# A change to a kernel

A Trainium2 kernel in raw Bass. Each change is traced through the code before it is run; then its result is given, and at the end why.

## The inputs

The reference program's inputs, by name, type and shape:

~~~text
L0_attn_hidden_states: float32 [1, 2048, 128]
L0_attn_Wi: float32 [128, 128]
L0_attn_Wg: float32 [128, 128]
L0_attn_Wo: float32 [128, 128]
L0_attn_A_diag: float32 [128]
L0_attn_B_param: float32 [128, 128, 2]
L0_attn_C_param: float32 [128, 128, 2]
L0_attn_D: float32 [128]
L0_attn_dt: float32 [128]
L0_attn_norm_weight: float32 [128]
L0_ffn_Wg: float32 [128, 128]
L0_ffn_bg: float32 [128]
L0_ffn_We: float32 [8, 128, 128]
L0_ffn_be: float32 [8, 128]
L1_attn_W_qkv: float32 [128, 384]
L1_attn_b_qkv: float32 [384]
L1_attn_W_o: float32 [128, 128]
L1_attn_b_o: float32 [128]
L1_ffn_Wqkv: float32 [6, 128, 3072]
L1_ffn_q_scale: float32 [6, 64]
L1_ffn_k_scale: float32 [6, 64]
L1_ffn_Wo: float32 [6, 1024, 128]
L1_ffn_ln_g: float32 [6, 128]
L1_ffn_ln_b: float32 [6, 128]
L1_ffn_W1: float32 [6, 128, 682]
L1_ffn_b1: float32 [6, 682]
L1_ffn_W2: float32 [6, 341, 128]
L1_ffn_b2: float32 [6, 128]
~~~

## The kernel

This version passes the check below. Parts that the changes do not touch are left out, as marked.

~~~python
import concourse.bass as bass
import concourse.mybir as mybir
from contextlib import ExitStack
fp32, bf16, u32 = mybir.dt.float32, mybir.dt.bfloat16, mybir.dt.uint32
ACT = mybir.ActivationFunctionType
ALU = mybir.AluOpType
AX = mybir.AxisListType
P = 128
T = 2048
TILES = T // P
BT = 512
BLOCKS = T // BT
DEPTH = 6
HEADS, DH = 16, 64
INNER = HEADS * DH
GROUPS = 4
GW = 4 * DH
WINDOW = 32
PREV = WINDOW
QC = 64
KC = QC + PREV
# ... lines 22 to 26 left out
KPROD = 8 * len(PRODUCTS)
CONSTS = (("ident", P), ("ones32", P), ("ones_mean", P), ("mask", 2 * 4 * KC), ("causal", 2 * P), ("iota8", 8),
# ... lines 29 to 35 left out
def normalise_and_transpose(nc, r, sem, k, to, to_first):
    with nc.Block() as block:
        @block.vector
        def _(dve):
# ... lines 40 to 47 left out
            for t in range(TILES):
                dve.tensor_scalar(r.x_norm[:, t, :], r.x[:, t, :], r.moments[:, t, 0:1], r.rstd[:, t:t + 1],
                                  ALU.subtract, ALU.mult).then_inc(sem.x_normed, 1)
        @block.scalar
        def _(act):
            act.wait_ge(sem.aggregated, (k + 1) * TILES)
            act.activation(r.std[:, :], r.moments[:, :, 1], ACT.Sqrt, bias=r.eps[:, 0:1]).then_inc(sem.std_ready, 1)
            for q in range(TILES // 4):
                act.wait_ge(sem.x_transposed, k * 4 + q + 1)
                act.copy(to[:, to_first + q * BT:to_first + (q + 1) * BT], r.banks[q][:, :]).then_inc(sem.x_copied, 1)
        @block.tensor
        def _(pe):
            for t in range(TILES):
                pe.wait_ge(sem.x_normed, k * TILES + t + 1)
                mm = pe.transpose(r.banks[t // 4][:, (t % 4) * P:(t % 4 + 1) * P], r.x_norm[:, t, :], r.ident[:, :])
                if t % 4 == 3:
                    mm.then_inc(sem.x_transposed, 1)
def oscillators(nc, r, sem):
# ... lines 66 to 68 left out
    with nc.Block() as block:
# ... lines 70 to 79 left out
        def _(pool):
            pool.wait_ge(sem.coefs_ready, 6)
            k = 0
            for s in range(r.N_POW - 1):
                m = r.powers[:, s, :]
                nxt = r.powers[:, s + 1, :]
                pool.tensor_tensor(r.pw_tmp[:, 0:1], m[:, 2:3], m[:, 3:4], ALU.mult).then_inc(sem.powered, 1)
                pool.tensor_tensor(r.pw_tmp[:, 1:2], m[:, 0:1], m[:, 1:2], ALU.add).then_inc(sem.powered, 1)
                pool.tensor_tensor(r.pw_tmp[:, 2:4], m[:, 0:2], m[:, 0:2], ALU.mult).then_inc(sem.powered, 1)
# ... lines 89 to 91 left out
                pool.tensor_scalar(nxt[:, 2:4], m[:, 2:4], r.pw_tmp[:, 1:2], None, ALU.mult).then_inc(sem.powered, 1)
# ... lines 93 to 95 left out
        def _(pe):
            pe.wait_ge(sem.wA_loaded, 80)
            for i in range(3):
                mm = pe.transpose(banks[4][:, i * P:(i + 1) * P], r.wA[:, i, :], r.ident[:, :])
            mm.then_inc(sem.wA_turned, 1)
            pe.wait_ge(sem.bc_split, 4)
            for i in range(4):
                mm = pe.transpose(banks[5][:, i * P:(i + 1) * P], r.bc[:, i, :], r.ident[:, :])
            mm.then_inc(sem.wA_turned, 1)
# ... lines 105 to 172 left out
        def _(dve):
# ... lines 174 to 183 left out
            link(dve.tensor_scalar(ct[:, 2:3], ca[:, 0:1], 0.0, co[:, 2:3], ALU.max, ALU.mult))
            link(dve.tensor_scalar(ct[:, 3:4], ct[:, 2:3], co[:, 2:3], 1.0, ALU.mult, ALU.add))
            link(dve.reciprocal(co[:, 0:1], ct[:, 3:4]))
            dve.tensor_scalar(co[:, 3:4], co[:, 0:1], co[:, 2:3], None, ALU.mult).then_inc(sem.coefs_ready, 1)
            dve.tensor_scalar(co[:, 1:2], ct[:, 2:3], co[:, 0:1], -1.0, ALU.mult, ALU.mult).then_inc(sem.coefs_ready, 1)
            dve.tensor_copy(r.powers[:, 0, 0:1], co[:, 0:1]).then_inc(sem.coefs_ready, 1)
            dve.tensor_copy(r.powers[:, 0, 1:2], co[:, 0:1]).then_inc(sem.coefs_ready, 1)
            dve.tensor_scalar(r.powers[:, 0, 2:3], ct[:, 2:3], co[:, 0:1], -1.0, ALU.mult, ALU.mult).then_inc(sem.coefs_ready, 1)
            dve.tensor_scalar(r.powers[:, 0, 3:4], co[:, 0:1], co[:, 2:3], None, ALU.mult).then_inc(sem.coefs_ready, 1)
            dve.tensor_scalar(r.diag_d[:, :], r.ident[:, :], ca[:, 2:3], None, ALU.mult).then_inc(sem.diag_ready, 1)
# ... lines 194 to 202 left out
            def run(z, y, counter, keep):
                with dve.Fori(0, ST // 4) as j4:
                    for i in range(4):
# ... lines 206 to 209 left out
                        dve.scalar_tensor_tensor(r.drive[:, :, :], y_old, co[:, 1:2], now, ALU.mult, ALU.add).then_inc(counter, 1)
                        dve.wait_ge(counter, done + 1)
                        dve.scalar_tensor_tensor(z, z, co[:, 0:1], r.drive[:, :, :], ALU.mult, ALU.add).then_inc(counter, 1)
                        dve.wait_ge(counter, done + 2)
                        dve.scalar_tensor_tensor(y, z, co[:, 2:3], y_old, ALU.mult, ALU.add).then_inc(counter, 1)
# ... lines 215 to 223 left out
            for s in range(r.LOG_CH):
# ... lines 225 to 229 left out
                dve.scalar_tensor_tensor(dst[:, 0, :, d:CH], zs, g[:, 0:1], src[:, 0, :, d:CH], ALU.mult, ALU.add).then_inc(sem.doubled, 1)
                dve.scalar_tensor_tensor(dst[:, 1, :, d:CH], zs, g[:, 3:4], src[:, 1, :, d:CH], ALU.mult, ALU.add).then_inc(sem.doubled, 1)
                k2 += 3
                dve.wait_ge(sem.doubled, k2)
                dve.scalar_tensor_tensor(dst[:, 0, :, d:CH], ysrc, g[:, 2:3], dst[:, 0, :, d:CH], ALU.mult, ALU.add).then_inc(sem.doubled, 1)
                dve.scalar_tensor_tensor(dst[:, 1, :, d:CH], ysrc, g[:, 1:2], dst[:, 1, :, d:CH], ALU.mult, ALU.add).then_inc(sem.doubled, 1)
# ... lines 236 to 244 left out
            for t in range(TILES + 2):
                if t < TILES:
# ... lines 247 to 249 left out
                    dve.tensor_tensor(r.silu[:, :], banks[t % 4][:, P:2 * P], r.sig[:, t % 2, :], ALU.mult).then_inc(sem.silu_ready, 1)
                    dve.wait_ge(sem.silu_ready, t + 1)
                    dve.tensor_tensor(r.gated[:, t % 2, :], banks[t % 4][:, 0:P], r.silu[:, :], ALU.mult).then_inc(sem.o_gated, 1)
# ... lines 253 to 256 left out
    with nc.Block() as block:
# ... lines 258 to 261 left out
        def _(dve):
# ... lines 263 to 265 left out
            for t in range(TILES):
                dve.scalar_tensor_tensor(r.x[:, t, :], r.a_out[:, t, :], r.rstd[:, t:t + 1], r.x[:, t, :], ALU.mult, ALU.add)
def experts(nc, r, sem):
    hT, banks = r.hT, r.banks
    with nc.Block() as block:
# ... lines 271 to 277 left out
        def _(pe):
            pe.wait_ge(sem.wB_loaded, 64)
            for t in range(TILES):
# ... lines 281 to 288 left out
                for h in range(2):
                    bank = banks[2 + 2 * (t % 2) + h]
                    pe.matmul(bank[:, :], hT[:, tok], r.wexp[:, 4 * h:4 * h + 4, :].rearrange("p e f -> p (e f)"), start=True, stop=False)
                    mm = pe.matmul(bank[:, :], r.ones_row[0:1, :], r.row_be[0:1, h * BT:(h + 1) * BT], start=False, stop=True)
                mm.then_inc(sem.experts_made, 1)
        @block.vector
        def _(dve):
            for t in range(TILES + 1):
                if t < TILES:
# ... lines 298 to 303 left out
                    dve.tensor_scalar(r.top_neg[:, p, :], r.top8[:, p, 0:1], -1.0, None, ALU.mult).then_inc(sem.top_neg, 1)
# ... lines 305 to 315 left out
                    dve.tensor_scalar(r.select[:, p, :], r.iota8[:, :], r.expert_f[:, p, :], r.top_p[:, p, :], ALU.is_equal, ALU.mult
# ... lines 317 to 342 left out
def causal_projections(nc, r, sem):
    hT, banks = r.hT, r.banks
    with nc.Block() as block:
# ... lines 346 to 360 left out
        def _(pe):
# ... lines 362 to 366 left out
            for t in range(TILES):
# ... lines 368 to 371 left out
                mm = pe.matmul(bank[:, (t % 4) * P:(t % 4 + 1) * P], r.ones_row[0:1, :], r.row_bv[0:1, :], start=False, stop=True)
                if t % 4 == 3:
                    mm.then_inc(sem.vC_made, 1)
        @block.vector
        def _(dve):
            dve.wait_ge(sem.wC_loaded, 96)
            for s in range(2):
                for b in range(BLOCKS):
                    dve.wait_ge(sem.qkC_made, s * BLOCKS + b + 1)
                    dve.tensor_scalar(r.qkf[:, s, b * BT:(b + 1) * BT], banks[4 * s + b][:, :], r.cols_bqk[:, s:s + 1],
                                      8 ** -0.5 if s == 0 else 1.0, ALU.add, ALU.mult).then_inc(sem.qkC_read, 1)
# ... lines 383 to 412 left out
def causal_attention(nc, r, sem):
# ... lines 414 to 421 left out
    def at(n, per_group, k):
        return n * per_group + (k + PRIMED)
    def first_query(b, kt):
        return max(0, kt - 4 * b) * P
    with nc.Block() as block:
        @block.sync
        def _(sp):
            def load(m):
                heads = bass.ds(m * NH, NH)
                for s, to in ((0, r.q_next), (1, r.k_next)):
                    sp.dma_start(to[0:KPROD, :, :], r.d_stack[s, heads].rearrange("h i d t -> (i d) h t")).then_inc(sem.stack_loaded, 16)
# ... lines 433 to 444 left out
        def _(pe):
            def maxima(m, i):
# ... lines 447 to 454 left out
                mm = pe.matmul(bank[:, 0:keys], r.q_next[0:KPROD, a, qt * P:(qt + 1) * P], r.k_next[0:KPROD, a, kb * BT:kb * BT + keys],
                               start=True, stop=not diag, skip_group_check=True)
                if diag:
                    mm = pe.matmul(bank[:, keys - P:keys], r.ident_bf[:, :], r.causal_bf[:, 0, :], start=False, stop=True, skip_group_check=True)
                mm.then_inc(sem.max_scored, 1)
# ... lines 460 to 464 left out
            def weights(n, i):
# ... lines 466 to 471 left out
                for h in range(2):
# ... lines 473 to 475 left out
                    mm = pe.matmul(bank[:, q0:BT], r.k_now[0:KPROD + 3, a, kt * P:(kt + 1) * P], r.q_now[0:KPROD + 3, a, b * BT + q0:(b + 1) * BT],
                                   start=True, stop=not diag, skip_group_check=True)
                    if diag:
                        mm = pe.matmul(bank[:, q0:q0 + P], r.ident_bf[:, :], r.causal_bf[:, 1, :], start=False, stop=True, skip_group_check=True)
                mm.then_inc(sem.weights_scored, 1)
            def values(n, i):
# ... lines 482 to 486 left out
                for h in range(2):
                    a = 2 * pair + h
                    mm = pe.matmul(acc[32 * a:32 * a + 32, q0:BT], r.v_now[:, kt, a, :], r.weights[:, i % 2, h, q0:BT],
                                   start=kt == 0, stop=kt == 4 * b + 3, skip_group_check=True)
                mm.then_inc(sem.valued, 1)
            def turn_outputs(n, b):
                pe.wait_ge(sem.acc_copied, at(n, BLOCKS, b + 1))
                pe.wait_ge(sem.outputs_taken, at(n, BLOCKS, b))
                for j in range(4):
                    mm = pe.transpose(misc[:, j * P:(j + 1) * P], r.acc_sb[:, j * P:(j + 1) * P], r.ident[:, :])
                mm.then_inc(sem.outputs_turned, 1)
# ... lines 498 to 539 left out
        def _(dve):
# ... lines 541 to 545 left out
            def finish_maxima(m):
# ... lines 547 to 550 left out
                dve.tensor_scalar(r.neg_max_c[:, 0:NH * TILES], r.max_c[:, :], -1.0, None, ALU.mult).then_inc(sem.max_ready_c, 1)
# ... lines 552 to 573 left out
            def take_outputs(n, b):
# ... lines 575 to 578 left out
                for j in range(4):
                    o = dve.tensor_tensor(r.attn_tok[:, 4 * b + j, bass.ds(n * 4 * 8, 32)].rearrange("p (a d) -> p a d", d=8),
                                          v[:, j, :, 0:8], r.inv_den[:, j, :].unsqueeze(2).to_broadcast([P, NH, 8]), ALU.mult)
# ... lines 582 to 622 left out
                    pe.matmul(banks[2 + u % 2][:, 0:P], r.aC_T[:, u % 2, :], r.woC[:, :], start=True, stop=False)
                    pe.matmul(banks[2 + u % 2][:, 0:P], r.ones_row[0:1, :], r.row_bo[0:1, :], start=False, stop=True).then_inc(sem.c_out, 1)
        @block.scalar
        def _(act):
            for t in range(TILES):
                act.wait_ge(sem.aC_turned, t + 1)
                if t >= 2:
                    act.wait_ge(sem.c_out, t - 1)
                act.copy(r.aC_T[:, t % 2, :], banks[t % 2][:, 0:P]).then_inc(sem.aC_copied, 1)
        @block.vector
        def _(dve):
            for t in range(TILES):
                dve.wait_ge(sem.c_out, t + 1)
                dve.tensor_tensor(r.x[:, t, :], r.x[:, t, :], banks[2 + t % 2][:, 0:P], ALU.add).then_inc(sem.c_added, 1)
def windowed_attention(nc, L, r, sem):
    ys, raw_q, raw_k, squares = r.ys, r.raw_q, r.raw_k, r.squares
    work, scores, pt_ps, out_ps = r.work_ps, r.scores_ps, r.pt_ps, r.out_ps
    def at(n, per_block, b, k):
        return n * (BLOCKS * per_block) + (b * per_block + k + PRIMED)
    PLACED = 16 * 12
    def exists(c, last):
        return c < BLOCKS or not last
    def run(engine, heads):
        first_blocks, _ = heads(L * GROUPS, 0, False)
        first_blocks()
        with engine.Fori(0, GROUPS - 1) as g:
            _, step = heads(L * GROUPS + g, g, False)
            for b in range(BLOCKS):
                step(b)
        _, step = heads(L * GROUPS + (GROUPS - 1), GROUPS - 1, True)
        for b in range(BLOCKS):
            step(b)
# ... lines 655 to 668 stand in the diff
        def _(sp):
            base = r.d_tab.rearrange("p (a n) -> p a n", a=4)
            for twice in range(2):
                sp.dma_start(r.tab_q[:, 2 * twice:2 * twice + 2, :], base[:, 0:2, PREV:]).then_inc(sem.tables_loaded, 16)
                sp.dma_start(r.tab_k[:, 2 * twice:2 * twice + 2, :], base[:, 2:4, :]).then_inc(sem.tables_loaded, 16)
            lay = bass.ds(L, 1)
            sp.dma_start(r.wo[:, :, :], r.d_wo[lay].rearrange("l (c p) n -> p (l c) n", p=P)).then_inc(sem.ffn_loaded, 16)
            sp.dma_start(r.w1[:, :], r.d_w1[lay].rearrange("l p n -> p (l n)")).then_inc(sem.ffn_loaded, 16)
            sp.dma_start(r.w2[:, 0:2, :], r.d_w2[lay, 0:2 * P].rearrange("l (c p) n -> p (l c) n", p=P)).then_inc(sem.ffn_loaded, 16)
            sp.dma_start(r.w2[0:INNER2 - 2 * P, 2, :], r.d_w2[lay, 2 * P:INNER2].rearrange("l p n -> p (l n)")).then_inc(sem.ffn_loaded, 16)
            def load_weights(n, g):
                sp.wait_ge(sem.weights_copied, n * 3 + PRIMED)
                for s in range(3):
                    sp.dma_start(r.w_stage[:, s, :],
                                 r.d_wqkv[lay, :, bass.ds(g * GW + s * INNER, GW)].rearrange("l p n -> p (l n)")
                                 ).then_inc(sem.weights_loaded, 16)
            load_weights(L * GROUPS, 0)
            place_heads(sp, L * GROUPS, 0)
            with sp.Fori(0, GROUPS - 1) as g:
                n = L * GROUPS + g
                load_weights(n + 1, g + 1)
                for b in range(BLOCKS):
                    place_heads(sp, n, b + 1)
            for b in range(BLOCKS - 1):
                place_heads(sp, L * GROUPS + (GROUPS - 1), b + 1)
        @block.tensor
        def _(pe):
            def heads(n, g, last):
                def project(c):
                    tokens = slice(PREV + c % BLOCKS * BT, PREV + (c % BLOCKS + 1) * BT)
                    if c % BLOCKS == 0:
                        pe.wait_ge(sem.weights_copied, (n + c // BLOCKS) * 3 + (2 + PRIMED))
                    for u in range(4):
                        if u < 2:
                            pe.wait_ge(sem.norm_read, at(n, 2, c, 0))
                        else:
# ... lines 705 to 726 stand in the diff
                            pe.wait_ge(sem.qk_read, at(n, 4, b, s + 3))
                        else:
                            pe.wait_ge(sem.v_read, at(n, 4, b - 1, s + 3))
                        pe.wait_ge(sem.squares_summed, at(n, 2, b, s + 1))
                        pe.matmul(work[s][:, :], r.ones32[:, :], squares[:, 2 * s, :], start=True, stop=True
                                  ).then_inc(sem.norm_made, 1)
                def score(b):
                    pe.wait_ge(sem.placed, at(n, PLACED, b, PLACED))
                    for u in range(4):
                        hp, jh = u // 2, u % 2
                        bank = scores[u]
                        pe.matmul(bank[:, 0:4 * KC], r.ident_bf[:, :], r.mask_bf[:, 0 if b == 0 and jh == 0 else 1, :],
                                  start=True, stop=False, skip_group_check=True)
                        for jj in range(2):
                            for odd in range(2):
                                c = 4 * jh + 2 * jj + odd
                                mm = pe.matmul(bank[64 * odd:64 * odd + 64, jj * 2 * KC:(jj + 1) * 2 * KC],
                                               r.q_pair[:, hp, c * QC:(c + 1) * QC],
                                               r.k_pair[:, hp, :, c * QC:c * QC + KC],
                                               start=False, stop=True, skip_group_check=True)
                        mm.then_inc(sem.scored, 1)
                def turn(b, a):
                    pe.wait_ge(sem.normalised, at(n, 4, b, a + 1))
                    if b or a:
                        pe.wait_ge(sem.turned_copied, at(n, 4, b, a))
                    else:
                        pe.wait_ge(sem.turned_copied, at(n, 4, 0, 0))
                    for j in range(4):
                        mm = pe.transpose(pt_ps[0:KC, j * P:(j + 1) * P], r.probs[:, a, j * KC:(j + 1) * KC], r.ident[:, :])
                    mm.then_inc(sem.turned, 1)
                def attend(b, a):
                    pe.wait_ge(sem.turned_copied, at(n, 4, b, a + 1))
                    if a % 2 == 0:
                        pe.wait_ge(sem.out_copied, at(n, 2, b, a // 2))
                    hp, jh = a // 2, a % 2
                    for jj in range(2):
                        for odd in range(2):
                            c = 4 * jh + 2 * jj + odd
                            for hh in range(2):
                                first = (2 * jj + hh) * P + odd * QC
                                head = 2 * hp + hh
                                mm = pe.matmul(out_ps[64 * hh:64 * hh + 64, c * QC:(c + 1) * QC],
                                               r.v_win[0:KC, b % 2, c, head * DH:(head + 1) * DH],
                                               r.turned_sb[0:KC, a % 2, first:first + QC],
                                               start=True, stop=True)
                    mm.then_inc(sem.attended, 1)
                def first_blocks():
# ... lines 774 to 794 stand in the diff
        def _(act):
            act.preload_act_table_set("natural_log_exp_and_others")
            def heads(n, g, last):
                def copy_raw(b, u):
                    if u == 0:
                        act.wait_ge(sem.multiplied, at(n, 8, b, 0))
                        act.wait_ge(sem.tail_copied, at(n, 1, b, 0))
                    act.wait_ge(sem.qk_made, at(n, 4, b, u + 1))
                    to = raw_q[:, u, :] if u < 2 else raw_k[:, u - 2, PREV:]
                    act.copy(to, work[u % 2][:, :]).then_inc(sem.qk_read, 1)
                def square(b, u):
                    act.wait_ge(sem.qk_read, at(n, 4, b, u + 1))
                    src = raw_q[:, u, :] if u < 2 else raw_k[:, u - 2, PREV:]
                    act.activation(squares[:, u, :], src, ACT.Square).then_inc(sem.squared, 1)
                def copy_v(b, v):
                    act.wait_ge(sem.v_made, at(n, 4, b, v + 1))
                    act.copy(r.v_win[0:KC, b % 2, 2 * v:2 * v + 2, :].rearrange("p c n -> p (c n)"),
                             work[v % 2][0:KC, :]).then_inc(sem.v_read, 1)
                def inverse_norms(b):
                    act.wait_ge(sem.rotated, at(n, 4, b, 0))
                    act.wait_ge(sem.norm_tail_copied, at(n, 1, b, 0))
                    to = (r.inv_q[:, :], r.inv_k[:, PREV:])
                    for s in range(2):
                        act.wait_ge(sem.norm_made, at(n, 2, b, s + 1))
                        act.activation(to[s], work[s][:, :], ACT.Ln, bias=r.tiny[:, 0:1],
                                       scale=float(2 ** 20)).then_inc(sem.norm_read, 1)
                    for s in range(2):
                        act.wait_ge(sem.norm_read, at(n, 2, b, s + 1))
                        act.activation(to[s], to[s], ACT.Exp, bias=r.half_shift[:, 0:1], scale=-0.5
                                       ).then_inc(sem.inverted_norms, 1)
                def exponentials(b, a):
                    act.wait_ge(sem.neg_max_ready, at(n, 4, b, a + 1))
                    for j in range(4):
                        e = act.activation(r.probs[:, a, j * KC:(j + 1) * KC], scores[a][:, j * KC:(j + 1) * KC], ACT.Exp,
                                           bias=r.neg_max[:, a, j:j + 1], scale=QK_SCALE,
                                           accum_out=r.sums[:, a, j:j + 1])
                    e.then_inc(sem.exponentiated, 1)
                def copy_out(b, pair):
                    act.wait_ge(sem.attended, at(n, 4, b, 2 * pair + 2))
                    act.copy(r.attn[:, bass.ds(g * 2 + pair, 1), b * BT:(b + 1) * BT].rearrange("p c n -> p (c n)"),
                             out_ps[:, :]).then_inc(sem.out_copied, 1)
                def first_blocks():
                    for u in range(4):
                        copy_raw(0, u)
                    for u in range(4):
                        square(0, u)
                    inverse_norms(0)
                    for u in range(4):
                        copy_raw(1, u)
                    for v in range(4):
                        copy_v(0, v)
                    for u in range(4):
                        square(1, u)
                    inverse_norms(1)
                def step(b):
                    for a in range(4):
                        exponentials(b, a)
                        if exists(b + 2, last):
                            copy_raw(b + 2, a)
                    if exists(b + 2, last):
                        for u in range(4):
                            square(b + 2, u)
                    if exists(b + 1, last):
                        for v in range(4):
                            copy_v(b + 1, v)
                    copy_out(b, 0)
                    if exists(b + 2, last):
                        inverse_norms(b + 2)
                    copy_out(b, 1)
                return first_blocks, step
            run(act, heads)
        @block.vector
        def _(dve):
            dve.memset(raw_k[:, :, 0:PREV], 0.0).then_inc(sem.tables_ready, 1)
            dve.memset(r.inv_k[:, 0:PREV], 0.0).then_inc(sem.tables_ready, 1)
            dve.memset(r.k_pair[:, :, :, :], 0.0).then_inc(sem.tables_ready, 1)
            lay = bass.ds(L, 1)
            dve.wait_ge(sem.tables_loaded, L * 64 + 64)
            for s, col in enumerate((0, 1, 1, 0)):
                dve.tensor_scalar(r.tab_q[:, s, :], r.tab_q[:, s, :], r.qk_scale[:, lay, col], None, ALU.mult
                                  ).then_inc(sem.tables_ready, 1)
                dve.tensor_scalar(r.tab_k[:, s, :], r.tab_k[:, s, :], r.qk_scale[:, lay, 2 + col], None, ALU.mult
                                  ).then_inc(sem.tables_ready, 1)
            dve.wait_ge(sem.tables_ready, L * 11 + 11)
            def heads(n, g, last):
                def take_weights(m):
                    dve.wait_ge(sem.weights_loaded, m * 48 + 48)
                    dve.wait_ge(sem.qk_read, at(m, 4, 0, 0))
                    for s in range(2):
                        dve.tensor_copy(r.w_qk[:, 2 * s:2 * s + 2, :].rearrange("p h (a d) -> p h a d", a=4),
                                        r.w_stage[:, s, :].rearrange("p (a h d) -> p h a d", a=4, h=2)
                                        ).then_inc(sem.weights_copied, 1)
                def take_v_weights(m):
                    dve.wait_ge(sem.v_read, at(m, 4, 0, 0))
                    dve.tensor_copy(r.w_v[:, :], r.w_stage[:, 2, :]).then_inc(sem.weights_copied, 1)
                def multiply(b, steps):
                    for step in steps:
                        s, plane = step % 4, (0, 1, 1, 0)[step % 4]
                        if step == 0:
                            dve.wait_ge(sem.summed, at(n, 4, b, 0))
                            dve.wait_ge(sem.rotated, at(n, 4, b, 0))
                        if step < 4:
                            dve.wait_ge(sem.qk_read, at(n, 4, b, plane + 1))
                            dve.tensor_tensor(r.prod_q[:, s, :], raw_q[:, plane, :], r.tab_q[:, s, :], ALU.mult
                                              ).then_inc(sem.multiplied, 1)
                        else:
                            if step == 4:
                                dve.wait_ge(sem.tail_copied, at(n, 1, b, 0))
                            dve.wait_ge(sem.qk_read, at(n, 4, b, plane + 3))
                            dve.tensor_tensor(r.prod_k[:, s, :], raw_k[:, plane, :], r.tab_k[:, s, :], ALU.mult
                                              ).then_inc(sem.multiplied, 1)
                def finish_rotation(b, half):
                    if half == 0:
# ... lines 908 to 921 stand in the diff
                                      AX.X, ALU.max).then_inc(sem.max_ready, 1)
                    dve.wait_ge(sem.max_ready, at(n, 4, b, a + 1))
                    dve.tensor_scalar(r.neg_max[:, a, :], r.row_max[:, a, :], -QK_SCALE, None, ALU.mult
                                      ).then_inc(sem.neg_max_ready, 1)
                def invert_sums(b, a):
                    dve.wait_ge(sem.exponentiated, at(n, 4, b, a + 1))
                    dve.reciprocal(r.inv_sums[:, a, :], r.sums[:, a, :]).then_inc(sem.sums_inverted, 1)
                def copy_turned(b, a):
                    dve.wait_ge(sem.turned, at(n, 4, b, a + 1))
                    if a >= 2:
                        dve.wait_ge(sem.attended, at(n, 4, b, a - 1))
                    else:
                        dve.wait_ge(sem.attended, at(n, 4, b, 0))
                    dve.tensor_copy(r.turned_sb[0:KC, a % 2, :], pt_ps[0:KC, :]).then_inc(sem.turned_copied, 1)
                def first_blocks():
                    take_weights(n)
                    take_v_weights(n)
                    multiply(0, range(8))
                    for half in range(4):
# ... lines 941 to 959 stand in the diff
                        take_v_weights(n + 1)
                return first_blocks, step
            run(dve, heads)
        @block.gpsimd
        def _(pool):
            def heads(n, g, last):
                def sum_products(b):
                    for x, prod in enumerate((r.prod_q, r.prod_k)):
                        for half, op in ((0, ALU.subtract), (1, ALU.add)):
                            pool.wait_ge(sem.multiplied, at(n, 8, b, 4 * x + 2 * half + 2))
                            pool.tensor_tensor(prod[:, 2 * half, :], prod[:, 2 * half, :], prod[:, 2 * half + 1, :], op
                                               ).then_inc(sem.summed, 1)
                def sum_squares(b):
                    for s in range(2):
                        pool.wait_ge(sem.squared, at(n, 4, b, 2 * s + 2))
                        pool.tensor_tensor(squares[:, 2 * s, :], squares[:, 2 * s, :], squares[:, 2 * s + 1, :], ALU.add
                                           ).then_inc(sem.squares_summed, 1)
                def copy_tail(b):
                    pool.wait_ge(sem.multiplied, at(n, 8, b, 8))
                    pool.wait_ge(sem.qk_read, at(n, 4, b, 4))
                    tail = raw_k[:, :, BT:BT + PREV]
                    pool.tensor_tensor(raw_k[:, :, 0:PREV], tail, r.zeros[:, :, :], ALU.add).then_inc(sem.tail_copied, 1)
                def copy_norm_tail(b):
                    pool.wait_ge(sem.inverted_norms, at(n, 2, b, 2))
                    pool.wait_ge(sem.rotated, at(n, 4, b, 4))
                    tail = r.inv_k[:, BT:BT + PREV]
                    pool.tensor_tensor(r.inv_k[:, 0:PREV], tail, r.zeros[:, 0, :], ALU.add).then_inc(sem.norm_tail_copied, 1)
                def normalise(b, a):
                    pool.wait_ge(sem.sums_inverted, at(n, 4, b, a + 1))
                    probs = r.probs[:, a, :].rearrange("p (j k) -> p j k", j=4)
                    pool.tensor_tensor(probs, probs, r.inv_sums[:, a, :].unsqueeze(2).to_broadcast([P, 4, KC]), ALU.mult
                                       ).then_inc(sem.normalised, 1)
# ... lines 992 to 999 left out
                def step(b):
                    for a in range(4):
                        normalise(b, a)
                    if exists(b + 1, last):
                        copy_norm_tail(b + 1)
                    if exists(b + 2, last):
# ... lines 1006 to 1010 left out
def output_and_ffn(nc, L, r, sem):
# ... lines 1012 to 1015 left out
    def at(per_block, b, k):
        return L * (BLOCKS * per_block) + (b * per_block + k + PRIMED)
    with nc.Block() as block:
# ... lines 1019 to 1027 left out
        def down(pe, b):
# ... lines 1029 to 1031 left out
            for m, (first, size) in enumerate(MID):
                mm = pe.matmul(banks[6][:, :], r.w2[0:size, m, :], r.inner[0:size, b % 2, m, :], start=m == 0, stop=m == 2)
            mm.then_inc(sem.ffn_made, 1)
        @block.tensor
        def _(pe):
            pe.wait_ge(sem.ffn_loaded, L * 64 + 64)
            for b in range(BLOCKS):
# ... lines 1039 to 1041 left out
                for c in range(8):
                    mm = pe.matmul(banks[b % 2][:, :], r.wo[:, c, :], r.attn[:, c, cols], start=c == 0, stop=c == 7)
                mm.then_inc(sem.projected_out, 1)
# ... lines 1045 to 1047 left out
            for b in range(BLOCKS):
# ... lines 1049 to 1053 left out
                for m, (first, size) in enumerate(MID):
                    for gate in (1, 0):
# ... lines 1056 to 1058 left out
                        elif b >= 1:
                            pe.wait_ge(sem.gate_applied, at(3, b, m - 2))
                        bank = banks[2 * m + gate]
                        pe.matmul(bank[0:size, :], r.w1[:, gate * INNER2 + first:gate * INNER2 + first + size],
# ... lines 1063 to 1072 left out
        def _(dve):
            for b in range(BLOCKS + 1):
# ... lines 1075 to 1087 left out
                if b >= 1:
                    c = b - 1
                    dve.wait_ge(sem.inverse_std, at(1, c, 1))
                    dve.tensor_tensor(r.scaled[:, c % 2, :], r.centred[:, c % 2, :], r.inv_std[:, :], ALU.mult).then_inc(sem.scaled, 1)
                    dve.wait_ge(sem.scaled, at(1, c, 1))
                    dve.tensor_scalar(r.normed[:, c, :], r.scaled[:, c % 2, :], r.ln_gb[:, lay, 0], r.ln_gb[:, lay, 1],
                                      ALU.mult, ALU.add).then_inc(sem.ffn_normed, 1)
            for b in range(BLOCKS):
                for m, (first, size) in enumerate(MID):
# ... lines 1097 to 1100 left out
                    dve.scalar_tensor_tensor(r.inner[0:size, b % 2, m, :], banks[2 * m][0:size, :], r.b1_now[0:size, m:m + 1],
                                             r.gate[0:size, m, :], ALU.add, ALU.mult).then_inc(sem.gate_applied, 1)
# ... lines 1103 to 1106 left out
            dve.tensor_copy(r.ys[0:64, PREV:], y[0:64, 1:]).then_inc(sem.attn_shifted, 1)
            dve.tensor_copy(r.ys[64:128, PREV:], y[64:128, 0:T]).then_inc(sem.attn_shifted, 1)
        @block.scalar
        def _(act):
# ... lines 1111 to 1123 left out
            for b in range(BLOCKS):
                for m, (first, size) in enumerate(MID):
# ... lines 1126 to 1132 left out
def semaphores(nc, ctx):
    sem = Record()
    sem.consts_loaded = ctx.enter_context(nc.semaphore("consts_loaded"))
    sem.x_loaded = ctx.enter_context(nc.semaphore("x_loaded"))
    sem.small_loaded = ctx.enter_context(nc.semaphore("small_loaded"))
    sem.cleared = ctx.enter_context(nc.semaphore("cleared"))
    sem.stats = ctx.enter_context(nc.semaphore("stats"))
    sem.aggregated = ctx.enter_context(nc.semaphore("aggregated"))
    sem.std_ready = ctx.enter_context(nc.semaphore("std_ready"))
    sem.rstd_ready = ctx.enter_context(nc.semaphore("rstd_ready"))
    sem.x_normed = ctx.enter_context(nc.semaphore("x_normed"))
    sem.x_transposed = ctx.enter_context(nc.semaphore("x_transposed"))
    sem.x_copied = ctx.enter_context(nc.semaphore("x_copied"))
    sem.wA_loaded = ctx.enter_context(nc.semaphore("wA_loaded"))
    sem.colsA_loaded = ctx.enter_context(nc.semaphore("colsA_loaded"))
    sem.powered = ctx.enter_context(nc.semaphore("powered"))
    sem.wA_turned = ctx.enter_context(nc.semaphore("wA_turned"))
    sem.bc_split = ctx.enter_context(nc.semaphore("bc_split"))
    sem.wA_ready = ctx.enter_context(nc.semaphore("wA_ready"))
    sem.xi_made = ctx.enter_context(nc.semaphore("xi_made"))
    sem.xi_copied = ctx.enter_context(nc.semaphore("xi_copied"))
    sem.bu_made = ctx.enter_context(nc.semaphore("bu_made"))
    sem.bu_copied = ctx.enter_context(nc.semaphore("bu_copied"))
    sem.diag_ready = ctx.enter_context(nc.semaphore("diag_ready"))
    sem.og_made = ctx.enter_context(nc.semaphore("og_made"))
    sem.o_gated = ctx.enter_context(nc.semaphore("o_gated"))
    sem.oT_copied = ctx.enter_context(nc.semaphore("oT_copied"))
    sem.aT_added = ctx.enter_context(nc.semaphore("aT_added"))
    sem.o_turned = ctx.enter_context(nc.semaphore("o_turned"))
    sem.aout_made = ctx.enter_context(nc.semaphore("aout_made"))
    sem.dt_exp = ctx.enter_context(nc.semaphore("dt_exp"))
    sem.sig_ready = ctx.enter_context(nc.semaphore("sig_ready"))
    sem.colchain = ctx.enter_context(nc.semaphore("colchain"))
    sem.coefs_ready = ctx.enter_context(nc.semaphore("coefs_ready"))
    sem.state_zeroed = ctx.enter_context(nc.semaphore("state_zeroed"))
    sem.osc1 = ctx.enter_context(nc.semaphore("osc1"))
    sem.osc2 = ctx.enter_context(nc.semaphore("osc2"))
    sem.osc_kept = ctx.enter_context(nc.semaphore("osc_kept"))
    sem.doubled = ctx.enter_context(nc.semaphore("doubled"))
    sem.silu_ready = ctx.enter_context(nc.semaphore("silu_ready"))
    sem.o_std = ctx.enter_context(nc.semaphore("o_std"))
    sem.o_rstd = ctx.enter_context(nc.semaphore("o_rstd"))
    sem.wB_loaded = ctx.enter_context(nc.semaphore("wB_loaded"))
    sem.router_exp = ctx.enter_context(nc.semaphore("router_exp"))
    sem.routed = ctx.enter_context(nc.semaphore("routed"))
    sem.experts_scaled = ctx.enter_context(nc.semaphore("experts_scaled"))
    sem.experts_made = ctx.enter_context(nc.semaphore("experts_made"))
    sem.top_found = ctx.enter_context(nc.semaphore("top_found"))
    sem.top_neg = ctx.enter_context(nc.semaphore("top_neg"))
    sem.index_found = ctx.enter_context(nc.semaphore("index_found"))
    sem.expert_found = ctx.enter_context(nc.semaphore("expert_found"))
    sem.expert_cast = ctx.enter_context(nc.semaphore("expert_cast"))
    sem.prob_ready = ctx.enter_context(nc.semaphore("prob_ready"))
    sem.selected = ctx.enter_context(nc.semaphore("selected"))
    sem.experts_summed = ctx.enter_context(nc.semaphore("experts_summed"))
    sem.moe_added = ctx.enter_context(nc.semaphore("moe_added"))
    sem.wC_loaded = ctx.enter_context(nc.semaphore("wC_loaded"))
    sem.parts_ready = ctx.enter_context(nc.semaphore("parts_ready"))
    sem.stacked = ctx.enter_context(nc.semaphore("stacked"))
    sem.qkC_made = ctx.enter_context(nc.semaphore("qkC_made"))
    sem.qkC_read = ctx.enter_context(nc.semaphore("qkC_read"))
    sem.vC_made = ctx.enter_context(nc.semaphore("vC_made"))
    sem.v_cleared = ctx.enter_context(nc.semaphore("v_cleared"))
    sem.vC_copied = ctx.enter_context(nc.semaphore("vC_copied"))
    sem.ones3_set = ctx.enter_context(nc.semaphore("ones3_set"))
    sem.ones_placed = ctx.enter_context(nc.semaphore("ones_placed"))
    sem.stack_loaded = ctx.enter_context(nc.semaphore("stack_loaded"))
    sem.max_split = ctx.enter_context(nc.semaphore("max_split"))
    sem.max_placed = ctx.enter_context(nc.semaphore("max_placed"))
    sem.taken = ctx.enter_context(nc.semaphore("taken"))
    sem.v_taken = ctx.enter_context(nc.semaphore("v_taken"))
    sem.part_max_done = ctx.enter_context(nc.semaphore("part_max_done"))
    sem.max_scored = ctx.enter_context(nc.semaphore("max_scored"))
    sem.max_ready_c = ctx.enter_context(nc.semaphore("max_ready_c"))
    sem.outputs_taken = ctx.enter_context(nc.semaphore("outputs_taken"))
    sem.max_turned = ctx.enter_context(nc.semaphore("max_turned"))
    sem.exp_done = ctx.enter_context(nc.semaphore("exp_done"))
    sem.weights_scored = ctx.enter_context(nc.semaphore("weights_scored"))
    sem.acc_copied = ctx.enter_context(nc.semaphore("acc_copied"))
    sem.valued = ctx.enter_context(nc.semaphore("valued"))
# ... lines 1213 to 1224 left out
    sem.rotated = ctx.enter_context(nc.semaphore("rotated"))
# ... lines 1226 to 1238 left out
    sem.summed = ctx.enter_context(nc.semaphore("summed"))
# ... lines 1240 to 1243 left out
    sem.qk_read = ctx.enter_context(nc.semaphore("qk_read"))
    sem.v_made = ctx.enter_context(nc.semaphore("v_made"))
    sem.v_read = ctx.enter_context(nc.semaphore("v_read"))
    sem.norm_made = ctx.enter_context(nc.semaphore("norm_made"))
    sem.norm_read = ctx.enter_context(nc.semaphore("norm_read"))
# ... lines 1249 to 1275 left out
def looped(sem):
    return (sem.qk_made, sem.qk_read, sem.v_made, sem.v_read, sem.norm_made, sem.norm_read, sem.norm_tail_copied,
# ... lines 1278 to 1283 left out
            sem.rotated, sem.scaled, sem.scored, sem.squared, sem.stack_loaded, sem.summed, sem.sums_inverted,
            sem.tail_copied, sem.taken, sem.turned, sem.turned_copied, sem.v_taken, sem.value_made, sem.valued,
            sem.variance_made, sem.weights_copied, sem.weights_scored)
def program(nc, ins, const, out):
    ctx = ExitStack()
    with ctx:
# ... lines 1290 to 1302 left out
        r.mask_bf = sb("mask_bf", [P, 2, 4 * KC], bf16)
# ... lines 1304 to 1314 left out
        first = {}
        k = 0
        for name, cols in CONSTS:
            first[name] = k
            k += cols
        with ExitStack() as own:
            mask_f = sb("mask_f", [P, 2, 4 * KC], within=own)
            causal_f = sb("causal_f", [P, 2, P], within=own)
            with nc.Block() as block:
                @block.sync
                def _(sp):
                    sp.dma_start(r.x[:, :, :], ins['L0_attn_hidden_states'].rearrange("o (t p) c -> p (o t) c", p=P)).then_inc(sem.x_loaded, 16)
                    for name, to in (("ident", r.ident[:, :]), ("ones32", r.ones32[:, :]), ("ones_mean", r.ones_mean[:, :]),
# ... lines 1328 to 1330 left out
                        sp.dma_start(to, const[:, first[name]:first[name] + n]).then_inc(sem.consts_loaded, 16)
# ... lines 1332 to 1429 left out
        r.d_tab = const[:, first["base_tab"]:]
        r.y = sb("y", [P, 1 + T])
        with ExitStack() as d:
            r.ys = sb("ys", [P, PREV + T], within=d)
# ... lines 1434 to 1447 left out
            with nc.Block() as block:
# ... lines 1449 to 1468 left out
                def _(dve):
                    dve.memset(r.b1[:, :, :], 0.0).then_inc(sem.b1_cleared, 1)
                    dve.memset(r.y[:, 0:1], 0.0).then_inc(sem.cleared, 1)
                    dve.memset(r.ys[:, 0:PREV], 0.0)
                    dve.memset(r.zeros[:, :, :], 0.0)
                    dve.wait_ge(sem.cleared, 1)
                    dve.tensor_copy(r.ys[0:64, PREV:], r.y[0:64, 1:]).then_inc(sem.y_shifted, 1)
                    dve.tensor_copy(r.ys[64:128, PREV:], r.y[64:128, 0:T]).then_inc(sem.y_shifted, 1)
            layers(nc, r, sem, sb)
        with ExitStack() as own:
            out_sb = sb("out_sb", [P, TILES, P], within=own)
            with nc.Block() as block:
                @block.tensor
                def _(pe):
                    for t in range(TILES):
                        mm = pe.transpose(r.banks[t // 4][:, (t % 4) * P:(t % 4 + 1) * P], r.y[:, 1 + t * P:1 + (t + 1) * P], r.ident[:, :])
                        if t % 4 == 3:
                            mm.then_inc(sem.y_turned, 1)
# ... lines 1487 to 1494 left out
                def _(sp):
                    to = out.rearrange("o (t p) c -> p (o t) c", p=P)
                    for q in range(4):
                        sp.wait_ge(sem.out_summed, q + 1)
                        sp.dma_start(to[:, 4 * q:4 * q + 4, :], out_sb[:, 4 * q:4 * q + 4, :]).then_inc(sem.out_stored, 16)
                    sp.wait_ge(sem.out_stored, 64)
LN_2_10 = 6.931471805599453
def layers(nc, r, sem, sb):
# ... lines 1503 to 1505 left out
    with nc.Fori(0, DEPTH) as L:
        with ExitStack() as a:
            r.w_stage = sb("w_stage", [P, 3, GW], within=a)
            r.w_qk = sb("w_qk", [P, 4, P], within=a)
            r.w_v = sb("w_v", [P, GW], within=a)
# ... lines 1511 to 1515 left out
            r.inv_q = sb("inv_q", [P, BT], within=a)
            r.inv_k = sb("inv_k", [P, BT + PREV], within=a)
            r.prod_q = sb("prod_q", [P, 4, BT], within=a)
            r.prod_k = sb("prod_k", [P, 4, BT + PREV], within=a)
            r.rot_q = sb("rot_q", [P, 2, BT], within=a)
            r.rot_k = sb("rot_k", [P, 2, BT + PREV], within=a)
            r.q_pair = sb("q_pair", [P, 2, BT], within=a)
            r.k_pair = sb("k_pair", [P, 2, 2, BT + PREV], within=a)
            r.v_win = sb("v_win", [P, 2, 8, GW], within=a)
            r.probs = sb("probs", [P, 4, 4 * KC], within=a)
# ... lines 1526 to 1542 left out
def constants():
# ... lines 1544 to 1548 left out
    q = np.arange(P)[:, None] % QC
    key = np.arange(KC)[None, :] - PREV
# ... lines 1551 to 1553 left out
    first = later.copy()
    for head in range(2):
        first[:QC, head * KC:head * KC + PREV] = -1e30
    c["mask"] = np.concatenate([first, later], 1)
# ... lines 1558 to 1560 left out
    half = np.arange(0, DH, 2, dtype=np.float64)[:, None]
    pos = np.arange(-PREV, BT, dtype=np.float64)[None, :]
    angle = pos / 10000.0 ** (half / DH)
    scale = ((half + 0.4 * DH) / (1.4 * DH)) ** ((pos - BT // 2) / (WINDOW // 2))
# ... lines 1565 to 1583 left out
~~~

## The check

Each version is built for the chip and then run in the instruction-level simulator with its race detector on. The run must end, and the outputs must be finite and agree with the reference within bounds. A version can fail by a data race, a semaphore race, a deadlock, NaN or inf, wrong values, a read of memory that it has not written, or a refusal by the build. The simulator fills memory that was never written with NaN and refuses most reads of bytes that still belong to an earlier tile.

## Change 1, to the kernel above

~~~diff
--- before.py
+++ after.py
@@ -655,14 +655,14 @@
     def place_heads(sp, n, b):
         for half in range(2):
             sp.wait_ge(sem.rotated, at(n, 4, b, half + 1))
-            for hp in range(2):
-                sp.dma_start(r.q_pair[64 * half:64 * half + 64, hp, :], r.rot_q[64 * hp:64 * hp + 64, half, :]
+            for a in range(4):
+                to = 64 * half + 32 * (a % 2)
+                sp.dma_start(r.k_pair[to:to + 32, a // 2, a % 2, :], r.rot_k[32 * a:32 * a + 32, half, :]
                              ).then_inc(sem.placed, 16)
         for half in range(2):
             sp.wait_ge(sem.rotated, at(n, 4, b, half + 3))
-            for a in range(4):
-                to = 64 * half + 32 * (a % 2)
-                sp.dma_start(r.k_pair[to:to + 32, a // 2, a % 2, :], r.rot_k[32 * a:32 * a + 32, half, :]
+            for hp in range(2):
+                sp.dma_start(r.q_pair[64 * half:64 * half + 64, hp, :], r.rot_q[64 * hp:64 * hp + 64, half, :]
                              ).then_inc(sem.placed, 16)
     with nc.Block() as block:
         @block.sync
@@ -705,22 +705,21 @@
                             pe.wait_ge(sem.qk_read, at(n, 4, c, u - 1))
                         pe.matmul(work[u % 2][:, :], r.w_qk[:, u, :], ys[:, tokens],
                                   start=True, stop=True).then_inc(sem.qk_made, 1)
-                def project_v(c):
-                    if c % BLOCKS == 0:
+                def project_v(c, v):
+                    if c % BLOCKS == 0 and v == 0:
                         pe.wait_ge(sem.weights_copied, (n + c // BLOCKS) * 3 + (3 + PRIMED))
-                    for v in range(4):
-                        if v >= 2:
-                            pe.wait_ge(sem.v_read, at(n, 4, c, v - 1))
-                        elif last and c == BLOCKS - 1:
-                            pe.wait_ge(sem.norm_read, at(n, 2, c, 2))
-                        else:
-                            pe.wait_ge(sem.qk_read, at(n, 4, c + 1, v + 3))
-                        for half in range(2):
-                            chunk = 2 * v + half
-                            first = c % BLOCKS * BT + chunk * QC
-                            mm = pe.matmul(work[v % 2][0:KC, half * GW:(half + 1) * GW], ys[:, first:first + KC], r.w_v[:, :],
-                                           start=True, stop=True)
-                        mm.then_inc(sem.v_made, 1)
+                    if v >= 2:
+                        pe.wait_ge(sem.v_read, at(n, 4, c, v - 1))
+                    elif last and c == BLOCKS - 1:
+                        pe.wait_ge(sem.norm_read, at(n, 2, c, 2))
+                    else:
+                        pe.wait_ge(sem.qk_read, at(n, 4, c + 1, v + 3))
+                    for half in range(2):
+                        chunk = 2 * v + half
+                        first = c % BLOCKS * BT + chunk * QC
+                        mm = pe.matmul(work[v % 2][0:KC, half * GW:(half + 1) * GW], ys[:, first:first + KC], r.w_v[:, :],
+                                       start=True, stop=True)
+                    mm.then_inc(sem.v_made, 1)
                 def norms(b):
                     for s in range(2):
                         if b == 0:
@@ -774,21 +773,22 @@
                     project(0)
                     norms(0)
                     project(1)
-                    project_v(0)
+                    for v in range(4):
+                        project_v(0, v)
                     norms(1)
                 def step(b):
                     score(b)
                     if exists(b + 2, last):
                         project(b + 2)
-                    if exists(b + 1, last):
-                        project_v(b + 1)
                     turn(b, 0)
-                    for a in range(1, 4):
-                        turn(b, a)
-                        attend(b, a - 1)
-                    if exists(b + 2, last):
-                        norms(b + 2)
-                    attend(b, 3)
+                    for a in range(4):
+                        if exists(b + 1, last):
+                            project_v(b + 1, a)
+                        if a < 3:
+                            turn(b, a + 1)
+                        elif exists(b + 2, last):
+                            norms(b + 2)
+                        attend(b, a)
                 return first_blocks, step
             run(pe, heads)
         @block.scalar
@@ -908,14 +908,10 @@
                         dve.wait_ge(sem.placed, at(n, PLACED, b, 0))
                         dve.wait_ge(sem.inverted_norms, at(n, 2, b, 2))
                         dve.wait_ge(sem.norm_tail_copied, at(n, 1, b, 0))
-                    if half < 2:
-                        dve.wait_ge(sem.summed, at(n, 4, b, half + 1))
-                        dve.scalar_tensor_tensor(r.rot_q[:, half, :], r.inv_q[:, :], 1e12,
-                                                 r.prod_q[:, 2 * half, :], ALU.min, ALU.mult).then_inc(sem.rotated, 1)
-                    else:
-                        dve.wait_ge(sem.summed, at(n, 4, b, half + 1))
-                        dve.scalar_tensor_tensor(r.rot_k[:, half - 2, :], r.inv_k[:, :], 1e12,
-                                                 r.prod_k[:, 2 * (half - 2), :], ALU.min, ALU.mult).then_inc(sem.rotated, 1)
+                        dve.wait_ge(sem.summed, at(n, 4, b, 4))
+                    to, inv, prod = (r.rot_k, r.inv_k, r.prod_k) if half < 2 else (r.rot_q, r.inv_q, r.prod_q)
+                    dve.scalar_tensor_tensor(to[:, half % 2, :], inv[:, :], 1e12, prod[:, 2 * (half % 2), :],
+                                             ALU.min, ALU.mult).then_inc(sem.rotated, 1)
                 def maximum(b, a):
                     dve.wait_ge(sem.scored, at(n, 4, b, a + 1))
                     dve.tensor_reduce(r.row_max[:, a, :], scores[a][:, 0:4 * KC].rearrange("p (j k) -> p j k", j=4),
@@ -941,19 +937,21 @@
                         finish_rotation(0, half)
                     multiply(1, range(8))
                 def step(b):
+                    maximum(b, 0)
+                    maximum(b, 1)
+                    maximum(b, 2)
+                    invert_sums(b, 0)
+                    maximum(b, 3)
                     for a in range(4):
-                        maximum(b, a)
-                        if a >= 2:
-                            invert_sums(b, a - 2)
-                    for half in range(4):
                         if exists(b + 1, last):
-                            finish_rotation(b + 1, half)
-                        if half < 2:
-                            invert_sums(b, half + 2)
-                    for a in range(4):
+                            finish_rotation(b + 1, a)
+                        if a < 3:
+                            invert_sums(b, a + 1)
+                        if a == 3 and exists(b + 2, last):
+                            multiply(b + 2, range(0, 2))
                         copy_turned(b, a)
-                        if exists(b + 2, last):
-                            multiply(b + 2, range(2 * a, 2 * a + 2))
+                    if exists(b + 2, last):
+                        multiply(b + 2, range(2, 8))
                     if not last and b == 1:
                         take_weights(n + 1)
                     if not last and b == 2:
~~~

### Trace

1. The diff, hunk by hunk.
   - `place_heads`: the four `k_pair` DMAs per half now follow `rotated` half+1, and the two `q_pair` DMAs per half follow half+3. Semaphores `rotated`, `placed`.
   - `project_v(c, v)`: one v per call. Banks `work[v % 2]`; semaphores `weights_copied`, `v_read`, `norm_read`, `qk_read`, `v_made`.
   - TensorE `first_blocks` and `step`: `project_v(b + 1, a)` is spread among `turn` and `attend`. Banks `work`, `pt_ps`, `out_ps`.
   - `finish_rotation`: K in halves 0 and 1, Q in halves 2 and 3. One wait on `summed` for 4 at half 0.
   - VectorE `step`: `maximum`, `invert_sums`, `finish_rotation`, `copy_turned` and `multiply` change order.
   - ScalarE's and GpSimd's `step` are not in the diff.

2. `place_heads` against `finish_rotation`. Half 0 writes `rot_k[:, 0, :]` and half 1 writes `rot_k[:, 1, :]`; the K DMAs wait for `at(n, 4, b, half + 1)`. Halves 2 and 3 write `rot_q[:, 0, :]` and `rot_q[:, 1, :]`; the Q DMAs wait for `half + 3`. The DMA count is 2*4 + 2*2 = 12, and 12*16 = 192 = `PLACED`. Could `score(b)` pass on a partial count? It waits for the full `at(n, PLACED, b, PLACED)`, and the Trainium skill's DMA page says that only the full count means all data has landed. This closes.

3. `summed`. GpSimd's `sum_products` issues four increments per block: q half 0, q half 1, k half 0, k half 1. The K rotation needs the third and fourth. `dve.wait_ge(sem.summed, at(n, 4, b, 4))` covers all four before half 0, and halves 1 to 3 come later on the same queue. The shapes match: `rot_k`, `inv_k` and `prod_k` are all BT + PREV wide, and the q trio is BT wide. Closed.

4. Work banks. For v 0 and 1, `project_v(b+1, v)` waits for `qk_read` at `(c + 1, v + 3)`. That is the copy of `project(b+2)`'s u = 2 + v out of the same `work[v]`. For v 2 and 3 it waits for `v_read` v - 1, the copy of v - 2. `norms(b+2)` waits for `v_read` at `(b+1, s+3)`, the copy of v = 2 + s. With `last` and c = 3, the `norm_read` wait for 2 covers the v 0 and 1 cases. No bank is overwritten while it is being read.

5. `v_win`. `copy_v(b+1, v)` writes slot (b+1) % 2, last read by `attend(b-1, ...)`. ScalarE has already passed `copy_out(b-1, 1)`, which waits for `attended` 4 of block b-1. Closed.

6. TensorE's new order by hand for n = 0, b = 0, `last` False, with semaphore values given relative to PRIMED. It runs `score(0)`, `project(2)`, `turn(0,0)`, `project_v(1,0)`, `turn(0,1)`, `attend(0,0)`, `project_v(1,1)`, `turn(0,2)`, `attend(0,1)`, `project_v(1,2)`, `turn(0,3)`, `attend(0,2)`, `project_v(1,3)`, `norms(2)`, `attend(0,3)`.

7. ScalarE's `step(0)`, unchanged. It runs exponentials 0 to 3 interleaved with `copy_raw(2, 0..3)`, then `square(2, 0..3)`, then `copy_v(1, 0..3)`. After those come `copy_out(0, 0)`, `inverse_norms(2)` and `copy_out(0, 1)`.

8. Does each `copy_v(1, v)` find its `v_made`? v = 0 needs `v_made` 1*4 + 1 = 5, from `project_v(1,0)`, which needs only `qk_read` of block 2 up to 3. v = 1 needs 6, from `project_v(1,1)`, after `attend(0,0)`. That attend waits for `turned_copied` 1 and `out_copied` 0, and both are reachable. v = 2 needs 7, from `project_v(1,2)`, after `attend(0,1)`; its own `v_read` wait is for the copy of v = 0. v = 3 needs 8, from `project_v(1,3)`.

9. Can TensorE reach `project_v(1,3)`? Before it stands `attend(0, 2)`. With a = 2 the line `if a % 2 == 0: pe.wait_ge(sem.out_copied, at(n, 2, b, a // 2))` asks for `out_copied` = 0*8 + 0*2 + 1 = 1 relative to PRIMED, one more than `attend(0, 0)` needed. In the printed code that increment comes only from `copy_out(0, 0)`: `act.copy(r.attn[...], out_ps[:, :]).then_inc(sem.out_copied, 1)`.

10. Can `copy_out(0, 0)` run first? Its own wait, `attended` 2, is met after `attend(0,1)`. On ScalarE, though, it follows `copy_v(1, 3)`, whose `act.wait_ge(sem.v_made, at(n, 4, b, v + 1))` asks for 8. At that moment `v_made` stands at 7, since `project_v(1,3)` has not been issued. The PSUM page of the Trainium skill calls ScalarE's queue strict FIFO and says that matmuls start and complete in program order, so neither engine can step over its wait.

11. The cycle is therefore TensorE `attend(0,2)` -> `out_copied` 1 -> ScalarE `copy_out(0,0)` -> behind `copy_v(1,3)` -> `v_made` 8 -> TensorE `project_v(1,3)` -> behind `attend(0,2)`. The old order issued all four `project_v(b+1)` before any turn, so `v_made` 8 came before the attends. Could priming hide this? Priming that supplied an extra `out_copied` would contradict the count that `at` uses for it: the a = 0 wait stands for exactly all earlier copies. The priming lines are left out, but `PRIMED` is the offset in every such wait.

12. VectorE before that point, b = 0. `maximum` 0, 1, 2, `invert_sums(0,0)` and `maximum(0,3)` need `scored` 4 and the first exponentials. `finish_rotation(1,0)` needs placed block 0, `inverted_norms(1)` from ScalarE's `first_blocks`, and the norm tail of block 0, whose GpSimd issue is in left-out lines. `multiply(2, 0..1)` before `copy_turned(0,3)` needs `qk_read` 1 and 2 of block 2, from `copy_raw(2,0)` and `copy_raw(2,1)`; those precede `copy_v`. No earlier stop is visible here.
   `copy_turned(0,2)` waits for `attended` 1 and `copy_turned(0,3)` for 2, before the overwrite of `turned_sb[a % 2]`. There is no race on that buffer.

13. Weighing. The rotation reorder, `placed`, the `work` banks and `v_win` are ordered by their waits. The cycle of step 11 is met in the first head group's first block, on every schedule, since it rests on program order and exact counts. No race or wrong value is seen before it. The forecast is that the kernel hangs with TensorE at `attend(0,2)` and ScalarE at `copy_v(1,3)`.

Verdict before the run: it deadlocks (chance of passing: 3 in 100).

### Result

The version deadlocked.

~~~text
DeadlockException: Deadlock detected!
simulate(): machine quiescent with 41 timeline(s) still parked — deadlock:
  core 0 I-6886: parked on SemWait { wait: SyncWait { sync_type: semaphore, id: 190, ant_name: Some("rotated"), wait_mode: sem_ge_reg, wait_value: None, wait_reg: Some("SP_tmp_6883") }, receive_overhead_ns: 0 }
  core 0 I-7239: parked on SemWait { wait: SyncWait { sync_type: semaphore, id: 195, ant_name: Some("out_copied"), wait_mode: sem_ge_reg, wait_value: None, wait_reg: Some("PE_tmp_7236") }, receive_overhead_ns: 29 }
  core 0 I-8321: parked on SemWait { wait: SyncWait { sync_type: semaphore, id: 210, ant_name: Some("v_made"), wait_mode: sem_ge_reg, wait_value: None, wait_reg: Some("Activation_tmp_8318") }, receive_overhead_ns: 8 }
[cut]
~~~

## Trying a fix

Steps 9 to 11 found it: I-7239 is TensorE's out_copied wait in attend(0, 2), I-8321 ScalarE's v_made wait in copy_v(1, 3). I-6886, SP on rotated, is likely downstream; the rest of the 41 is cut. Copying out pair 0 before copy_v 3 breaks the cycle.

~~~diff
--- before.py
+++ after.py
@@ -855,8 +855,9 @@
                         for u in range(4):
                             square(b + 2, u)
-                    if exists(b + 1, last):
-                        for v in range(4):
+                    for v in range(4):
+                        if v == 3:
+                            copy_out(b, 0)
+                        if exists(b + 1, last):
                             copy_v(b + 1, v)
-                    copy_out(b, 0)
                     if exists(b + 2, last):
                         inverse_norms(b + 2)
~~~

copy_out(b, 0) needs attended 2, which TensorE gives before project_v(b+1, 2). It then frees attend(b, 2), and project_v(b+1, 3) follows. norms(b+2) still finds v_read 3 and 4, and the last block still copies pair 0. Every semaphore keeps its total count. The remaining risk is a second fault behind the hang, in the VectorE order or the left-out GpSimd lines; the printed waits show none. Chance of passing: 88 in 100.

The patched version passed the check.

The run confirms that copying out pair 0 before `copy_v(b + 1, 3)` ends the deadlock; the patched version was not run on a chip. This cures the fault and keeps every part of the change. The fourth value copy now stands behind `attended` 2, but its projection already follows `attend(b, 2)`, which waits for that copy of pair 0, so the patch adds no new order between the two copies. The message prints no wait value, so `attend(0, 2)` and `copy_v(1, 3)` are read from the code.

## Why change 1 failed

The deciding rule is in the code: each of two engines stands at a wait whose increment lies behind the other engine's wait. Before the change TensorE issued all four value projections of block b + 1 ahead of any turn, which protected the same ScalarE lines. The Trainium skill's PSUM page calls ScalarE's queue strict FIFO and says matmuls start and complete in program order, so a chip would hang too; not run.

The trace in hindsight. Steps 9 to 11 decided it, and they hold. Step 11 rests on `PRIMED` as a common offset, its priming lines being left out, and step 12 leaves the first norm tail to left-out GpSimd lines. The result settles that priming does not hide the cycle. It does not show which block or head group stopped, so step 13's first block remains the code's inference. The patched version leaves the K-first rotation, the `placed` order and the VectorE order as they were, so the check found nothing against them.

To carry over. When one engine's work is interleaved more finely, write its new order beside the unchanged order of the engine that consumes it. For each piece moved behind a wait, check that the consumer's increment for that wait does not stand behind the consumer's own wait for that piece.
